# A change to a kernel

A Trainium2 kernel in raw Bass. Each change is traced through the code before it is run; then its result is given, and at the end why.

## The inputs

From the reference program:

~~~python
kernel_name = 'mk_seq_postln_d1_jaxref_r4_eec7fc'
_drawn_inputs = setup_inputs
def setup_inputs(seed: int=0):
    np.random.seed(seed)
    _w = jnp.asarray
    def _L0_attn_setup():
        import jax, jax.numpy as jnp
        import numpy as np
        B, T, C = (2, 512, 256)
        N_HEAD = 16
        HEAD_DIM = C // N_HEAD
        ATTN_MODE = 'local'
        LOCAL_ATTN_CTX = 64
        def build_mask(n, attn_mode, local_attn_ctx):
            i = jnp.arange(n)[:, None]
            j = jnp.arange(n)[None, :]
            causal = j <= i
            if attn_mode == 'all':
                return causal
            if attn_mode == 'local':
                return causal & (j >= i - local_attn_ctx)
            if attn_mode == 'strided':
                return causal & (j % local_attn_ctx == 0)
            raise ValueError(attn_mode)
        key = jax.random.key(seed)
        k1, k2, k3 = jax.random.split(key, 3)
        s = 0.02
        return {'x': jax.random.normal(k1, (B, T, C), dtype=jnp.float32), 'W_attn': jax.random.normal(k2, (C, 3 * C), dtype=jnp.float32) * s, 'b_attn': jnp.zeros((3 * C,), dtype=jnp.float32), 'W_proj': jax.random.normal(k3, (C, C), dtype=jnp.float32) * s, 'b_proj': jnp.zeros((C,), dtype=jnp.float32)}
    _L0_attn_in = _L0_attn_setup()
    def _L0_ffn_setup():
        import jax, jax.numpy as jnp
        import numpy as np
        LN_EPS = 1e-12
        key = jax.random.key(seed)
        ks = jax.random.split(key, 8)
        B, S, H, I, E = (4, 512, 256, 1024, 8)
        sH = 1.0 / np.sqrt(H)
        sI = 1.0 / np.sqrt(I)
        return {'hidden_states': jax.random.normal(ks[0], (B, S, H), dtype=jnp.float32), 'Wr': jax.random.uniform(ks[1], (E, H), jnp.float32, -sH, sH), 'W1': jax.random.uniform(ks[2], (E, H, I), jnp.float32, -sH, sH), 'b1': jax.random.uniform(ks[3], (E, I), jnp.float32, -sH, sH), 'Wo': jax.random.uniform(ks[4], (I, H), jnp.float32, -sI, sI), 'bo': jax.random.uniform(ks[5], (H,), jnp.float32, -sI, sI), 'gamma': jnp.ones((H,), jnp.float32), 'beta': jnp.zeros((H,), jnp.float32)}
    _L0_ffn_in = _L0_ffn_setup()
    _d = {'L0_attn_x': _L0_attn_in['x'], 'L0_attn_W_attn': _L0_attn_in['W_attn'], 'L0_attn_b_attn': _L0_attn_in['b_attn'], 'L0_attn_W_proj': _L0_attn_in['W_proj'], 'L0_attn_b_proj': _L0_attn_in['b_proj'], 'L0_ffn_Wr': _L0_ffn_in['Wr'], 'L0_ffn_W1': _L0_ffn_in['W1'], 'L0_ffn_b1': _L0_ffn_in['b1'], 'L0_ffn_Wo': _L0_ffn_in['Wo'], 'L0_ffn_bo': _L0_ffn_in['bo'], 'L0_ffn_gamma': _L0_ffn_in['gamma'], 'L0_ffn_beta': _L0_ffn_in['beta']}
    _x0 = _d['L0_attn_x']
    _d['L0_attn_x'] = jax.random.normal(jax.random.fold_in(jax.random.key(seed), 1), (2, 2048, 256), dtype=_x0.dtype)
    del _x0
    return _d
def setup_inputs(seed=0):
    import zlib
    import numpy as np
    out = dict(_drawn_inputs(seed))
    spreads = {'L0_attn_b_attn': (0.0, 0.1),
     'L0_attn_b_proj': (0.0, 0.1),
     'L0_ffn_gamma': (1.0, 0.2),
     'L0_ffn_beta': (0.0, 0.1)}
    factors = {'L0_attn_W_attn': 3.177, 'L0_ffn_b1': 8.0, 'L0_ffn_bo': 5.907}
    for name, (base, spread) in spreads.items():
        noise = np.random.default_rng([zlib.crc32(name.encode()), seed]).standard_normal(out[name].shape)
        drawn = base * np.exp(spread * noise) if base else spread * noise
        out[name] = jnp.asarray(drawn.astype(out[name].dtype))
    for name, factor in factors.items():
        out[name] = (out[name] * factor).astype(out[name].dtype)
    return out
~~~

## The kernel

This version passes the check below. Parts that the changes do not touch are left out, as marked.

~~~python
import concourse.bass as bass
from concourse import mybir
from contextlib import ExitStack
def attention_then_routed_ffn(
    nc: bass.Bass,
    x: bass.AP,
    w_attn: bass.AP,
    b_attn: bass.AP,
    w_proj: bass.AP,
    b_proj: bass.AP,
    w_router: bass.AP,
    w1: bass.AP,
# ... lines 13 to 18 left out
):
    f32, f16, bf16 = mybir.dt.float32, mybir.dt.float16, mybir.dt.bfloat16
# ... lines 21 to 23 left out
    AX = mybir.AxisListType
    P = 128
    B, T, C = x.shape
    E, _, I = w1.shape
    N = B * T
    HEADS = 16
    HD = C // HEADS
    BLK = 64
    SCALE = float(HD) ** -0.5
    TILES = N // P
    SEQ = T // P
    CC = C // P
    PAIRS = HEADS // 2
# ... lines 37 to 41 left out
    LEAD = 4
    VRING = 4
    VW = 3 * HD
    IC = I // P
    HALF = P // 2
    MIXED = E // 2
    SLOT_TILES = TILES + MIXED
    ENTRIES = TILES + 2 * MIXED
    SOURCES = 3 * E
# ... lines 51 to 53 left out
    W_UP = 64.0
    W_DOWN = 1.0 / W_UP
# ... lines 56 to 61 left out
    UNITS = E * CC
    assert UNITS * 2 == TILES and TILES % 2 == 0 and SLOT_TILES % 2 == 0 and LEAD % 2 == 0 and SEQ % 2 == 0
    x_rows = x.rearrange("b (t p) c -> (b t) p c", p=P)
# ... lines 65 to 69 left out
    def wait(eng, sem, count):
        if not isinstance(count, int) or count > 0:
            eng.wait_ge(sem, count)
    ctx = ExitStack()
    with ctx:
        def sb(name, shape, dt):
            return ctx.enter_context(nc.sbuf_tensor(name, shape, dt))
        def sem(name):
# ... lines 78 to 99 stand in the diff
        ident = sb("ident", [P, P], f32)
# ... lines 101 to 103 left out
        spread = sb("spread", [P, UNITS_T, P], f16)
        before = sb("before", [P, P], bf16)
# ... lines 106 to 113 stand in the diff
        ks = [sb(f"ks{k}", [P, 2, HEADS, 2 * P], f16) for k in range(2)]
        v_odd = [sb(f"v_odd{k}", [P, PAIRS, VW], f32) for k in range(VRING)]
        v_even = [sb(f"v_even{k}", [P, PAIRS, VW], f32) for k in range(VRING)]
# ... lines 117 to 128 left out
        attT = [sb(f"attT_{s}", [P, UNITS_T, BLK], f16) for s in ("hi", "lo")]
        y = sb("y", [P, C], f32)
        stats = sb("stats", [P, 6], f32)
# ... lines 132 to 150 stand in the diff
        pad_at = sb("pad_at", [1, E], i32)
        total = sb("total", [1, E], f32)
        thresholds = sb("thresholds", [1, E, 2 * TILES + 1], f32)
# ... lines 154 to 156 left out
        begin = sb("begin", [1, SOURCES + 1], f32)
# ... lines 158 to 204 left out
        ps = ctx.enter_context(nc.psum_tensor("ps", [P, 8, 512], f32))
        def ps_x(t):
# ... lines 207 to 222 stand in the diff
        ps_sx = [ps[:, 6 + k, 0:CC * P].rearrange("p (k t) -> p k t", k=CC) for k in range(2)]
# ... lines 224 to 230 stand in the diff
        vtop_ld = [sem(f"vtop_ld{k}") for k in range(2)]
        vlow_ld = [sem(f"vlow_ld{k}") for k in range(2)]
        w1_ld = [sem(f"w1_ld{k}") for k in range(2)]
        fill_st, pad_st = sem("fill_st"), sem("pad_st")
        disp_st = [sem(f"disp_st{k}") for k in range(2)]
        consts_done, consts_step, masks_done, zeros_done, less_step = sem("consts_done"), sem("consts_step"), sem("masks_done"), sem("zeros_done"), sem("less_step")
# ... lines 237 to 243 stand in the diff
        v_done, v_out = sem("v_done"), sem("v_out")
        s_done, mx_done, mxT_done, mxT_out = sem("s_done"), sem("mx_done"), sem("mxT_done"), sem("mxT_out")
        st_done, exp_done, pv_done = sem("st_done"), sem("exp_done"), sem("pv_done")
        rden_done, rdenh_done, rdenp_done, rdenT_done, rdenT_out, att_done = sem("rden_done"), sem("rdenh_done"), sem("rdenp_done"), sem("rdenT_done"), sem("rdenT_out"), sem("att_done")
# ... lines 248 to 259 stand in the diff
        xr_ld = [sem(f"xr_ld{k}") for k in range(2)]
# ... lines 261 to 269 left out
        QK_LOADS, ATTN_LOADS, SMALL_LOADS, FFN_LOADS = 2, 3, 2, 4
        QK_STORES, ROW_STORES = 6, 3
        N_CONSTS = 1
        def apart(eng):
            eng.wait_ge(attn_w_ld, 16 * ATTN_LOADS)
        def a_tile(t):
# ... lines 276 to 282 stand in the diff
            return sum(4 + 2 * (n > 0) for n in range(g % 2, g + 1, 2))
# ... lines 284 to 297 left out
        def entries(t):
            return [t] if t < TILES else [2 * t - TILES, 2 * t - TILES + 1]
        def landed(t):
            return sum(len(entries(n)) for n in range(t % 2, t + 1, 2))
# ... lines 302 to 313 stand in the diff
            sp.dma_start(bp[:, :], b_proj.unsqueeze(0).broadcast_to([P, C])).then_inc(attn_w_ld, 16)
            def constant_rows(k):
                sp.dma_start(qs[k][1:ALIGNED:2, :, :],
                             ident_w[0:STACK, :].unsqueeze(1).broadcast_to([STACK, HEADS, 2 * P])).then_inc(rows_st[k], 16)
# ... lines 318 to 335 left out
            def stacks_begin(g):
                k = g % 2
                sp.wait_ge(qk_st[k], 16 * QK_STORES * (g // 2 + 1))
                wait(sp, st_done, 4 * (2 * g - 2))
                q, new = stack_sources(g)
                sp.dma_start(qs[k][0:ALIGNED:2, :, :].rearrange("r (h m) n -> r h (m n)", m=CC),
                             q.rearrange("r h m n -> r h (m n)")).then_inc(stack_ld[k], 16)
                windows(g, 0, new)
            def stacks_end(g):
                k = g % 2
                q, new = stack_sources(g)
                windows(g, 1, new)
                sp.dma_start(ks[k][0:ALIGNED:2, 1, :, :].rearrange("r (h m) n -> r h (m n)", m=CC),
                             new.rearrange("r h m n -> r h (m n)")).then_inc(stack_ld[k], 16)
            for it in range(FIRST, LAST + 1):
                m = it
                if a_tile(m):
                    sp.wait_ge(v_out, m + 1)
                    wait(sp, pv_done, 4 * (m - VRING) + 4)
                    sp.dma_start(v_even[m % VRING][BLK:P, :, :], v_odd[m % VRING][0:BLK, :, :])\
                        .then_inc(vtop_ld[m % 2], 16)
                    if a_tile(m + 1):
# ... lines 358 to 363 stand in the diff
                    wait(sp, w1l_done, n - 1)
                    sp.dma_start(w1_in[:, cols], w1_units[n // 2][:, cols]).then_inc(w1_ld[n % 2], 16)
# ... lines 366 to 378 stand in the diff
                    sp.dma_start(slots[E * REGION:SLOTS, :].rearrange("(j p) c -> p j c", p=P),
                                 fill[:, :].unsqueeze(1).broadcast_to([P, E, ROW])).then_inc(fill_st, 16)
                if it == 4:
# ... lines 382 to 390 stand in the diff
                    for part in range(2):
# ... lines 392 to 433 left out
        def _(pool):
# ... lines 435 to 497 left out
            link(nc.gpsimd.affine_select(out=before[:, :], in_=ones_b[:, :], compare_op=ALU.is_ge, fill=0.0,
                                         base=-1, pattern=[[1, P]], channel_multiplier=-1))
# ... lines 500 to 506 stand in the diff
                           allow_small_or_imprecise_dtypes=True)
# ... lines 508 to 517 left out
            count_up(half_no[:, :], [[1, 2 * MIXED]], TILES)
            count_up(half_up[:, :].rearrange("p (t h) -> p t h", h=2), [[1, MIXED], [1, 2]])
# ... lines 520 to 526 stand in the diff
                    pool.wait_ge(slot_done, n + 1)
                    pool.wait_ge(x1_done, n + 1)
                    nc.gpsimd.indirect_dma_start(
                        out=slots, out_offset=bass.IndirectOffsetOnAxis(ap=slot_of[n % 2][:, :], axis=0),
                        in_=row[n % 2][:, :], in_offset=None, bounds_check=SLOTS - 1, oob_is_err=False)\
                        .then_inc(disp_st[n % 2], 16)
                n = it - 2
# ... lines 534 to 548 stand in the diff
                    wait(pool, number_done, n - 2)
                    nc.gpsimd.tensor_tensor(row[n % 2][:, C:ROW], row[n % 2][:, C:ROW], two_tiles[:, :], ALU.add)\
                        .then_inc(number_done, 1)
# ... lines 552 to 593 left out
        def _(act):
# ... lines 595 to 606 left out
            for it in range(FIRST, LAST + 1):
                def exps(step):
# ... lines 609 to 614 left out
                    nc.scalar.activation(probs[:, u, :, :, :], ps_t[step].rearrange("p (i e q) -> p i e q", i=STRIPS, e=2),
                                         ACT.Exp, scale=SCALE).then_inc(exp_done, 1)
                def maxima_rows(b):
                    q = qs[it // 2 % 2][ALIGNED:P, :, it % 2 * P + b * BLK:it % 2 * P + b * BLK + BLK]
                    nc.scalar.activation(q.rearrange("p (i h) n -> p i h n", i=STRIPS),
# ... lines 620 to 650 stand in the diff
# ... lines 651 to 672 left out
                if it == FIRST + 3:
# ... lines 674 to 682 stand in the diff
# ... lines 683 to 716 left out
        def _(dve):
            dve.wait_ge(ident_done, 1)
            nc.vector.tensor_reduce(less[:, :], ident[:, 1:P:4], AX.X, ALU.add).then_inc(less_step, 1)
# ... lines 720 to 725 stand in the diff
                nc.vector.scalar_tensor_tensor(wa[1][:, k, 0:2 * C], wa_in[:, k, 0:2 * C], W_UP, wa[0][:, k, 0:2 * C],
                                               ALU.mult, ALU.subtract)
            dve.wait_ge(whi_done, 2)
            nc.vector.scalar_tensor_tensor(bqk[32:33, :], bqk_in[:, :], W_UP, bqk[0:1, :],
                                           ALU.mult, ALU.subtract).then_inc(wlo_done, 1)
            for it in range(FIRST, LAST + 1):
                def maxima(step):
# ... lines 733 to 738 left out
# ... lines 739 to 753 stand in the diff
                    dve.wait_ge(bn_done, old + 1)
                    wait(dve, rstd_done, old)
                    nc.vector.bn_aggr(meanvar[:, :], stats[:, :]).then_inc(mv_done, 1)
# ... lines 757 to 763 left out
                if a_tile(done):
# ... lines 765 to 768 left out
                    dve.wait_ge(rden_done, done + 1)
                    nc.vector.tensor_copy(rden_hi[:, :], rden[:, :]).then_inc(rdenh_done, 1)
# ... lines 771 to 804 stand in the diff
                    piece, cols = done // 2, slice(done % 2 * I // 2, (done % 2 + 1) * I // 2)
                    dve.wait_ge(w1h_done, done + 1)
# ... lines 807 to 813 left out
                if a_tile(new):
                    dve.wait_ge(qkh_done, new + 1)
                    wait(dve, qk_st[new // 2 % 2], 16 * QK_STORES * (new // 4))
                    hi, lo = (qk[new // 2 % 2][s][:, :, :, new % 2 * P:new % 2 * P + P].rearrange("p w m t -> p (w m) t")
                              for s in range(2))
# ... lines 819 to 850 stand in the diff
                                                   wo[0][:, wo_piece(it), :], ALU.mult, ALU.subtract).then_inc(wlo_done, 1)
            step = [0]
            def link(ins):
# ... lines 854 to 860 stand in the diff
                                         thresholds[:, :, :], ALU.is_gt))
            link(nc.vector.tensor_tensor(full_runs, total[:, :].unsqueeze(2).broadcast_to([1, E, TILES]),
# ... lines 863 to 955 left out
        def _(pe):
# ... lines 957 to 968 left out
            for it in range(FIRST, LAST + 1):
# ... lines 970 to 995 left out
                def scores_t(step):
# ... lines 997 to 1007 left out
                    for i in range(STRIPS):
                        for e in range(2):
                            at = i * P + e * BLK
# ... lines 1011 to 1017 stand in the diff
                    c, b, u = unit(step)
                    pe.wait_ge(exp_done, 4 * done + step + 1)
# ... lines 1020 to 1034 left out
                    last.then_inc(pv_done, 1)
                scores(0)
                scores(1)
# ... lines 1038 to 1047 stand in the diff
                values(1)
                for t in turned(it):
                    pe.wait_ge(xin_ld[t % 3], 16 * (t // 3 + 1))
                    if t >= LEAD:
                        pe.wait_ge(qkh_done, t)
                        pe.wait_ge(qkl_done, t)
# ... lines 1054 to 1080 stand in the diff
                    for m in range(CC):
                        last = nc.tensor.transpose(ps_mx[:, :, m, :], mx[it % 2][:, :], ident_b[:, :])
                    last.then_inc(mxT_done, 1)
                def queries_keys(ms):
# ... lines 1085 to 1093 left out
                    for m in ms:
# ... lines 1095 to 1097 left out
                        last = product(dst, [(wa[0][:, k, cols], wa[1][:, k, cols]) for k in range(CC)],
                                       [(xT[new % 4][0][:, k, :], xT[new % 4][1][:, k, :]) for k in range(CC)], start=False)
                    if ms[-1] == 2 * CC - 1:
                        last.then_inc(qk_done, 1)
# ... lines 1102 to 1108 stand in the diff
                            last = mm(ps_rden[r, u, :], spread[:, u, r], rden_parts[:, :], start=True, stop=True,
                                      tile_position=(0, 32 * i), skip_group_check=True)
                    last.then_inc(rdenT_done, 1)
                if it < 0:
# ... lines 1113 to 1139 stand in the diff
                    pe.wait_ge(xa_ld[p], 16 * landed(j + 2))
                    wait(pe, sl_done, j + 1)
                    for k in range(CC):
                        last = nc.tensor.transpose(ps_sx[p][:, k, :], xa[p][:, k * P:(k + 1) * P], ident[:, :])
# ... lines 1144 to 1209 left out
~~~

## The check

Each version is built for the chip and then run in the instruction-level simulator with its race detector on. The run must end, and the outputs must be finite and agree with the reference within bounds. A version can fail by a data race, a semaphore race, a deadlock, NaN or inf, wrong values, a read of memory that it has not written, or a refusal by the build. The simulator fills memory that was never written with NaN and refuses most reads of bytes that still belong to an earlier tile.

## Change 1, to the kernel above

~~~diff
--- before.py
+++ after.py
@@ -78,22 +78,26 @@
             return ctx.enter_context(nc.semaphore(name))
         wa_in = sb("wa_in", [P, CC, 3 * C], f32)
         bqk_in = sb("bqk_in", [1, 2 * C], f32)
-        wa = [sb(f"wa_{s}", [P, CC, 3 * C], f16) for s in ("hi", "lo")]
-        wp = [sb(f"wp_{s}", [P, CC, C], f16) for s in ("hi", "lo")]
+        wa = [sb(f"wa_{s}", [P, CC, 3 * C + E], f16) for s in ("hi", "lo")]
+        wp = [sb(f"wp_{s}", [P, CC, C + E], f16) for s in ("hi", "lo")]
         wo = [sb(f"wo_{s}", [P, IC, C], f16) for s in ("hi", "lo")]
         w1s = [sb(f"w1_{s}", [P, UNITS, I], f16) for s in ("hi", "lo")]
         w1_in = sb("w1_in", [P, I], f32)
         wp_in = w1s[1][:, UNITS - 5, :].bitcast(f32).rearrange("p (k c) -> p k c", c=C)
+        wpT = w1s[1][:, UNITS - 6, :].bitcast(f32).rearrange("p (c r) -> p c r", c=CC)
+        bvT, bpT = (w1s[1][:, UNITS - 7, n * 2 * C:(n + 1) * 2 * C].bitcast(f32).rearrange("p (k t) -> p k t", k=CC)
+                    for n in range(2))
         wo_in = w1s[1][:, UNITS - 4:UNITS, :].rearrange("p u i -> p (u i)").bitcast(f32).rearrange("p (k c) -> p k c", c=C)
         bqk = sb("bqk", [P, 2 * C], f16)
         ones16 = sb("ones16", [P, P], f16)
         bv = sb("bv", [P, C], f32)
-        bv_up = sb("bv_up", [P, C], f32)
         bp = sb("bp", [P, C], f32)
         past_bias = sb("past_bias", [P, 2, C], f32)
         bo, bet = past_bias[:, 0, :], past_bias[:, 1, :]
         gam = sb("gam", [P, C], f32)
         wr_in = sb("wr_in", [E, C], f32)
+        wr_mean = sb("wr_mean", [E, 1], f32)
+        lb = sb("lb", [P, E], f32)
         wrT = sb("wrT", [P, CC, E], f32)
         b1_in = sb("b1_in", [E * IC, P], f32)
         b1T = sb("b1T", [P, E * IC], f32)
@@ -106,8 +110,10 @@
         ones_b = sb("ones_b", [P, P], bf16)
         fill = sb("fill", [P, ROW], f32)
         power, zero, eps_outer, eps_ffn = (sb(n, [P, 1], f32) for n in ("power", "zero", "eps_outer", "eps_ffn"))
-        xin = [sb(f"xin{k}", [P, C], f32) for k in range(3)]
-        xres = [sb(f"xres{k}", [P, C], f32) for k in range(2)]
+        XRING = 9
+        xin = [sb(f"xin{k}", [P, C], f32) for k in range(6)]
+        wa_room = wa_in[:, :, :].rearrange("p k n -> p (k n)")
+        xin = [b[:, :] for b in xin] + [wa_room[:, k * C:(k + 1) * C] for k in range(XRING - 6)]
         xT = [[sb(f"xT{k}_{s}", [P, CC, P], f16) for s in ("hi", "lo")] for k in range(4)]
         qk = [[sb(f"qk{k}_{s}", [P, 2, CC, 2 * P], f16) for s in ("hi", "lo")] for k in range(2)]
         qs = [sb(f"qs{k}", [P, HEADS, 2 * P], f16) for k in range(2)]
@@ -132,19 +138,20 @@
         meanvar = sb("meanvar", [P, 2], f32)
         veps = sb("veps", [P, 1], f32)
         rstd = sb("rstd", [P, 1], f32)
-        x1T = sb("x1T", [P, CC, P], f32)
+        less_mean = sb("less_mean", [P, 1], f32)
+        shift_by = sb("shift_by", [P, 1], f32)
         row = [sb(f"row{k}", [P, ROW], f32) for k in range(2)]
         two_tiles = sb("two_tiles", [P, 1], f32)
+        lx = sb("lx", [P, 4, E], f32)
         logits = sb("logits", [P, E], f32)
         desc = sb("desc", [P, E], f32)
         top = sb("top", [P, 1], f32)
         pick = sb("pick", [P, E], f32)
         first = sb("first", [P, 1], f32)
         onehot = sb("onehot", [P, E], bf16)
-        next_slot = sb("next_slot", [P, E], f32)
-        place = sb("place", [P, E], f32)
+        place = [sb(f"place{k}", [P, 2, E], f32) for k in range(2)]
+        next_slot = place[1 - TILES % 2][:, 1, :]
         placed = sb("placed", [P, E], f32)
-        slot_f = sb("slot_f", [P, 1], f32)
         slot_of = [sb(f"slot_of{k}", [P, 1], i32) for k in range(2)]
         region_at = sb("region_at", [1, E], f32)
         table_in = sb("table_in", [1, 1], f32)
@@ -207,16 +214,19 @@
             return ps[:, 0 if t >= LEAD else 4 + t % 2, 0:CC * P].rearrange("p (k t) -> p k t", k=CC)
         def ps_qk(t):
             return ps[:, 6 if t < LEAD and t % 2 else 0, :].rearrange("p (w m t) -> p w m t", w=2, m=CC)
-        ps_x1 = ps[:, 1, 0:CC * P].rearrange("p (k t) -> p k t", k=CC)
-        ps_proj = ps[:, 1, 0:C]
-        ps_v = ps[:, 1, 0:C]
+        ps_proj = ps[:, 1, 0:C + E]
+        ps_v = ps[:, 1, 0:C + E]
         ps_s = [ps[:, k, :] for k in (2, 5, 2, 3)]
         ps_t = [ps[:, k, :] for k in (4, 5, 3, 4)]
         ps_num = ps[:, 6, 0:UNITS_T * BLK].rearrange("p (u q) -> p u q", u=UNITS_T)
         ps_den = ps[:, 6, 448:448 + BLK]
         ps_rden = ps[:, 7, 0:UNITS_T * BLK].rearrange("p (u q) -> p u q", u=UNITS_T)
-        ps_lg = ps[:, 7, 0:E]
-        ps_rank = ps[:, 7, 0:2 * E]
+        ps_rank = ps[:, 7, C:C + 2 * E].rearrange("p (a e) -> p a e", a=2)
+        ps_wpT = ps[:, 2, :].rearrange("p (c r) -> p c r", c=CC)
+        ps_bT = [ps[:, b, 0:C].rearrange("p (k t) -> p k t", k=CC) for b in (3, 2)]
+        ps_bp = ps[:, 3, C:2 * C]
+        ps_wr = ps[:, 7, 320:320 + CC * E].rearrange("p (k e) -> p k e", k=CC)
+        ps_lb = ps[:, 7, 384:384 + E]
         ps_mx = ps[0:P - ALIGNED, 2, 0:P].bitcast(bf16).rearrange("p (e m n) -> p e m n", e=2, m=CC)
         ps_h = [ps[:, 2 * k:2 * k + 2, :] for k in range(2)]
         ps_y = [ps[:, 4 + k, 0:C] for k in range(2)]
@@ -224,7 +234,6 @@
         qk_w_ld, v_w_ld, attn_w_ld = sem("qk_w_ld"), sem("v_w_ld"), sem("attn_w_ld")
         small_ld, ffn_w_ld = sem("small_ld"), sem("ffn_w_ld")
         xin_ld = [sem(f"xin_ld{k}") for k in range(3)]
-        xres_ld = [sem(f"xres_ld{k}") for k in range(2)]
         rows_st = [sem(f"rows_st{k}") for k in range(2)]
         qk_st = [sem(f"qk_st{k}") for k in range(2)]
         stack_ld = [sem(f"stack_ld{k}") for k in range(2)]
@@ -237,7 +246,8 @@
         ident_done, bqk_clear = sem("ident_done"), sem("bqk_clear")
         last_done = sem("last_done")
         window_done = [sem(f"window_done{k}") for k in range(2)]
-        whi_done, wlo_done, bvup_done = sem("whi_done"), sem("wlo_done"), sem("bvup_done")
+        whi_done, wlo_done = sem("whi_done"), sem("wlo_done")
+        centre_step, turned_out, bias_done, lb_done = sem("centre_step"), sem("turned_out"), sem("bias_done"), sem("lb_done")
         setupT_done, setupT_out = sem("setupT_done"), sem("setupT_out")
         xT_done, xh_done, xl_done = sem("xT_done"), sem("xh_done"), sem("xl_done")
         qk_done, qkh_done, qkl_done = sem("qk_done"), sem("qkh_done"), sem("qkl_done")
@@ -248,12 +258,12 @@
         ah_done, al_done = sem("ah_done"), sem("al_done")
         proj_done, xrb_done, y_done = sem("proj_done"), sem("xrb_done"), sem("y_done")
         bn_done, mv_done, rstd_done = sem("bn_done"), sem("mv_done"), sem("rstd_done")
-        x1_done, number_done, x1T_done, x1T_out = sem("x1_done"), sem("number_done"), sem("x1T_done"), sem("x1T_out")
-        lg_done, lg_out = sem("lg_done"), sem("lg_out")
+        x1_done, number_done, shift_done = sem("x1_done"), sem("number_done"), sem("shift_done")
+        lx_done, lg_done = sem("lx_done"), sem("lg_done")
         w1h_done, w1l_done = sem("w1h_done"), sem("w1l_done")
         top_done, pick_done, first_done, onehot_done = sem("top_done"), sem("pick_done"), sem("first_done"), sem("onehot_done")
-        rank_done, place_done, next_done, placed_done = sem("rank_done"), sem("place_done"), sem("next_done"), sem("placed_done")
-        slotf_done, slot_done, pads_known = sem("slotf_done"), sem("slot_done"), sem("pads_known")
+        rank_done, place_done, placed_done = sem("rank_done"), sem("place_done"), sem("placed_done")
+        slot_done, pads_known = sem("slot_done"), sem("pads_known")
         table_step, bases_known, slots_known = sem("table_step"), sem("bases_known"), sem("slots_known")
         number_out = sem("number_out")
         xa_ld = [sem(f"xa_ld{k}") for k in range(2)]
@@ -276,7 +286,7 @@
             return 0 <= t < TILES
         def upto(t):
             return min(t + 1, TILES)
-        FIRST, LAST = -LEAD, TILES + 3
+        FIRST, LAST = -LEAD, TILES + 2
         def unit(step):
             return step % CC, step // CC, 2 * (step % CC) + step // CC
         def stack_loads(g):
@@ -302,12 +312,12 @@
         block = ctx.enter_context(nc.Block())
         @block.sync
         def _(sp):
-            sp.dma_start(xin[0][:, :], x_rows[0]).then_inc(xin_ld[0], 16)
+            sp.dma_start(xin[0], x_rows[0]).then_inc(xin_ld[0], 16)
             w_attn_in = w_attn.rearrange("(k p) n -> p k n", p=P)
             sp.dma_start(wa_in[:, :, 0:2 * C], w_attn_in[:, :, 0:2 * C]).then_inc(qk_w_ld, 16)
             sp.dma_start(bqk_in[:, :], b_attn[0:2 * C].unsqueeze(0)).then_inc(qk_w_ld, 16)
             for k in range(1, 3):
-                sp.dma_start(xin[k][:, :], x_rows[k]).then_inc(xin_ld[k], 16)
+                sp.dma_start(xin[k], x_rows[k]).then_inc(xin_ld[k], 16)
             sp.dma_start(wa_in[:, :, 2 * C:3 * C], w_attn_in[:, :, 2 * C:3 * C]).then_inc(v_w_ld, 16)
             sp.dma_start(bv[:, :], b_attn[2 * C:3 * C].unsqueeze(0).broadcast_to([P, C])).then_inc(attn_w_ld, 16)
             sp.dma_start(wp_in, w_proj.rearrange("(k p) n -> p k n", p=P)).then_inc(attn_w_ld, 16)
@@ -358,6 +368,12 @@
                         wait(sp, pv_done, 4 * (m + 1 - VRING) + 4)
                         sp.dma_start(v_even[(m + 1) % VRING][0:BLK, :, :], v_odd[m % VRING][BLK:P, :, :])\
                             .then_inc(vlow_ld[(m + 1) % 2], 16)
+                if it % 2 == 0 and a_tile(it + 2):
+                    stacks_begin((it + 2) // 2)
+                    if it < 0:
+                        stacks_end((it + 2) // 2)
+                if it % 2 == 1 and it > 0 and a_tile(it + 1):
+                    stacks_end((it + 1) // 2)
                 n = it
                 if a_tile(n):
                     cols = slice(n % 2 * I // 2, (n % 2 + 1) * I // 2)
@@ -366,13 +382,10 @@
                 n = it + LEAD + 2
                 if a_tile(n) and n > 2:
                     wait(sp, xT_done, n - 2)
-                    sp.dma_start(xin[n % 3][:, :], x_rows[n]).then_inc(xin_ld[n % 3], 16)
-                if it % 2 == 0 and a_tile(it + 2):
-                    stacks_begin((it + 2) // 2)
-                    if it < 0:
-                        stacks_end((it + 2) // 2)
-                if it % 2 == 1 and it > 0 and a_tile(it + 1):
-                    stacks_end((it + 1) // 2)
+                    wait(sp, y_done, n + 1 - XRING)
+                    if 6 <= n < XRING:
+                        sp.wait_ge(wlo_done, 2)
+                    sp.dma_start(xin[n % XRING], x_rows[n]).then_inc(xin_ld[n % 3], 16)
                 if it == FIRST + 2:
                     constant_rows(1)
                 if it == 2:
@@ -382,9 +395,6 @@
                     sp.dma_start(wo_in, w_out.rearrange("(k p) n -> p k n", p=P)).then_inc(ffn_w_ld, 16)
                     for dst, src in ((bo, b_out), (gam[:, :], gamma), (bet, beta)):
                         sp.dma_start(dst, src.unsqueeze(0).broadcast_to([P, C])).then_inc(ffn_w_ld, 16)
-                if a_tile(it):
-                    wait(sp, y_done, it - 1)
-                    sp.dma_start(xres[it % 2][:, :], x_rows[it]).then_inc(xres_ld[it % 2], 16)
                 n = it + LEAD
                 if n % 2 == 1 and a_tile(n):
                     g = n // 2
@@ -500,7 +510,7 @@
             for k in range(2):
                 nc.gpsimd.iota(row[k][:, C:ROW], pattern=[[0, 1]], base=k * P, channel_multiplier=1,
                                allow_small_or_imprecise_dtypes=True)
-            for start in (next_slot[:, :], region_at[:, :], begin[:, 0:E]):
+            for start in (place[1][:, 1, :], region_at[:, :], begin[:, 0:E]):
                 nc.gpsimd.iota(start, pattern=[[REGION, E]], base=0, channel_multiplier=0,
                                allow_small_or_imprecise_dtypes=True)
             nc.gpsimd.iota(desc[:, :], pattern=[[-1, E]], base=E, channel_multiplier=0,
@@ -520,7 +530,7 @@
             count_up(second[:, :].rearrange("p (t h) -> p t h", h=2), [[0, MIXED], [HALF, 2]]).then_inc(consts_done, 1)
             pool.wait_ge(attn_w_ld, 16 * ATTN_LOADS)
             for it in range(FIRST, LAST + 1):
-                n = it - 4
+                n = it - 3
                 if a_tile(n):
                     apart(pool)
                     wait(pool, number_done, n - 1)
@@ -534,15 +544,20 @@
                 if a_tile(n):
                     pool.wait_ge(mv_done, n + 1)
                     wait(pool, x1_done, n)
+                    nc.gpsimd.tensor_tensor(less_mean[:, :], zero[:, :], meanvar[:, 0:1], ALU.subtract)
                     nc.gpsimd.tensor_tensor(veps[:, :], meanvar[:, 1:2], eps_outer[:, :], ALU.add)\
                         .then_inc(veps_done, 1)
                     pool.wait_ge(veps_done, n + 1)
                     nc.gpsimd.tensor_tensor(rstd[:, :], veps[:, :], power[:, :], ALU.pow).then_inc(rstd_done, 1)
+                    pool.wait_ge(rstd_done, n + 1)
+                    nc.gpsimd.tensor_tensor(shift_by[:, :], less_mean[:, :], rstd[:, :], ALU.mult)\
+                        .then_inc(shift_done, 1)
                 n = it - 1
                 if a_tile(n):
-                    pool.wait_ge(xres_ld[n % 2], 16 * (n // 2 + 1))
-                    nc.gpsimd.tensor_tensor(xres[n % 2][:, :], xres[n % 2][:, :], bp[:, :], ALU.add)\
-                        .then_inc(xrb_done, 1)
+                    if n == 0:
+                        pool.wait_ge(bias_done, 1)
+                    pool.wait_ge(xT_done, n + 1)
+                    nc.gpsimd.tensor_tensor(xin[n % XRING], xin[n % XRING], bp[:, :], ALU.add).then_inc(xrb_done, 1)
                 n = it - 2
                 if a_tile(n) and n >= 2:
                     wait(pool, disp_st[n % 2], 16 * (n // 2))
@@ -620,31 +635,41 @@
                                          ps_mx.rearrange("p e m n -> p (e m) n").unsqueeze(1)
                                          .broadcast_to([P - ALIGNED, STRIPS, 2 * CC, BLK]),
                                          ACT.Copy, scale=1.0 / ONE).then_inc(mxT_out, 1)
-                new, old, routed = it + LEAD, it - 2, it - 3
+                new, old = it + LEAD, it - 2
                 for t in turned(it):
                     act.wait_ge(xT_done, t + 1)
                     wait(act, v_done, t - 3)
                     nc.scalar.activation(xT[t % 4][0][:, :, :], ps_x(t), ACT.Copy).then_inc(xh_done, 1)
-                if a_tile(routed):
-                    act.wait_ge(lg_done, routed + 1)
-                    wait(act, onehot_done, routed)
-                    nc.scalar.activation(logits[:, :], ps_lg, ACT.Copy).then_inc(lg_out, 1)
                 if it == FIRST + 1:
                     act.wait_ge(v_w_ld, 16)
                     nc.scalar.activation(wa[0][:, :, 2 * C:3 * C], wa_in[:, :, 2 * C:3 * C], ACT.Copy, scale=W_UP)\
                         .then_inc(whi_done, 1)
                 if it == FIRST + 2:
                     act.wait_ge(setupT_done, 1)
-                    nc.scalar.activation(wrT[:, :, :], ps[:, 1, 0:CC * E].rearrange("p (k e) -> p k e", k=CC), ACT.Copy)
+                    ps_wrT = ps[:, 1, 0:CC * E].rearrange("p (k e) -> p k e", k=CC)
+                    nc.scalar.activation(wa[0][:, :, 3 * C:3 * C + E], ps_wrT, ACT.Copy, scale=W_UP)
+                    nc.scalar.activation(wrT[:, :, :], ps_wrT, ACT.Copy)
                     nc.scalar.activation(b1T[:, :], ps[:, 1, P:P + E * IC], ACT.Copy).then_inc(setupT_out, 1)
+                if it == FIRST + 3:
+                    act.wait_ge(setupT_done, 3)
+                    nc.scalar.activation(wp[0][:, :, C:C + E], ps_wr, ACT.Copy, scale=W_UP)
                     act.wait_ge(attn_w_ld, 16 * ATTN_LOADS)
-                    nc.scalar.activation(bv_up[:, :], bv[:, :], ACT.Copy, scale=W_UP).then_inc(bvup_done, 1)
-                if it == FIRST + 3:
-                    nc.scalar.activation(wp[0][:, :, :], wp_in, ACT.Copy, scale=W_UP).then_inc(whi_done, 1)
+                    nc.scalar.activation(wp[0][:, :, 0:C], wp_in, ACT.Copy, scale=W_UP).then_inc(whi_done, 1)
                 if wo_piece(it):
                     act.wait_ge(ffn_w_ld, 16 * FFN_LOADS)
                     nc.scalar.activation(wo[0][:, wo_piece(it), :], wo_in[:, wo_piece(it), :], ACT.Copy, scale=W_UP)\
                         .then_inc(whi_done, 1)
+                if a_tile(it + 1):
+                    m = it + 1
+                    act.wait_ge(v_done, m + 1)
+                    if m == 0:
+                        act.wait_ge(consts_done, N_CONSTS)
+                    wait(act, pv_done, 4 * (m - VRING) + 4)
+                    wait(act, vtop_ld[m % 2], 16 * ((m - VRING) // 2 + 1))
+                    wait(act, vlow_ld[(m + 1) % 2], 16 * ((m - VRING) // 2 + 1))
+                    nc.scalar.activation(
+                        v_odd[m % VRING][:, :, :].rearrange("p s (e d) -> p s e d", d=HD)[:, :, 0:3:2, :],
+                        ps_v[:, 0:C].rearrange("p (s e d) -> p s e d", e=2, d=HD), ACT.Copy).then_inc(v_out, 1)
                 cur = a_tile(it)
                 if cur:
                     act.wait_ge(mxT_done, it + 1)
@@ -674,9 +699,11 @@
                     window_rows(1, 0)
                     window_rows(1, 1)
                 if a_tile(old):
-                    act.wait_ge(x1T_done, old + 1)
-                    wait(act, lg_done, old)
-                    nc.scalar.activation(x1T[:, :, :], ps_x1, ACT.Copy).then_inc(x1T_out, 1)
+                    act.wait_ge(y_done, old + 1)
+                    act.wait_ge(shift_done, old + 1)
+                    wait(act, disp_st[old % 2], 16 * (old // 2))
+                    nc.scalar.activation(row[old % 2][:, 0:C], y[:, :], ACT.Identity, bias=shift_by[:, :], scale=rstd[:, :])\
+                        .then_inc(x1_done, 1)
                 if cur:
                     exps(2)
                     exps(3)
@@ -720,6 +747,12 @@
             dve.wait_ge(less_step, 1)
             nc.vector.tensor_scalar(less[:, :], less[:, :], -1.0, None, ALU.mult).then_inc(less_step, 1)
             dve.wait_ge(less_step, 2)
+            dve.wait_ge(small_ld, 16 * SMALL_LOADS)
+            nc.vector.tensor_reduce(wr_mean[:, :], wr_in[:, :], AX.X, ALU.add).then_inc(centre_step, 1)
+            dve.wait_ge(centre_step, 1)
+            nc.vector.tensor_scalar(wr_mean[:, :], wr_mean[:, :], 1.0 / C, None, ALU.mult).then_inc(centre_step, 1)
+            dve.wait_ge(centre_step, 2)
+            nc.vector.tensor_scalar(wr_in[:, :], wr_in[:, :], wr_mean[:, :], None, ALU.subtract).then_inc(centre_step, 1)
             nc.vector.memset(ks[0][0:ALIGNED, 0, :, 0:BLK], 0.0).then_inc(zeros_done, 1)
             dve.wait_ge(whi_done, 1)
             for k in range(CC):
@@ -739,15 +772,22 @@
                     nc.vector.tensor_reduce(mx[it % 2][:, at:at + STRIPS],
                                             ps_s[step].rearrange("p (i k) -> p i k", k=P), AX.X, ALU.max)\
                         .then_inc(mx_done, 1)
-                new, done, old, routed = it + LEAD, it - 1, it - 2, it - 3
+                new, done, old = it + LEAD, it - 1, it - 2
+                def router_x(m):
+                    dve.wait_ge(v_out, m + 1)
+                    wait(dve, lg_done, m - 3)
+                    nc.vector.tensor_tensor(lx[:, m % 4, :], ps_v[:, C:C + E], lb[:, :], ALU.add).then_inc(lx_done, 1)
                 maxima(0)
                 maxima(1)
                 if a_tile(old):
                     dve.wait_ge(proj_done, old + 1)
                     dve.wait_ge(xrb_done, old + 1)
                     wait(dve, x1_done, old)
-                    nc.vector.scalar_tensor_tensor(y[:, :], ps_proj, W_DOWN, xres[old % 2][:, :],
+                    nc.vector.scalar_tensor_tensor(y[:, :], ps_proj[:, 0:C], W_DOWN, xin[old % XRING],
                                                    ALU.mult, ALU.add).then_inc(y_done, 1)
+                    dve.wait_ge(lx_done, old + 1)
+                    wait(dve, pick_done, old)
+                    nc.vector.tensor_tensor(logits[:, :], ps_proj[:, C:C + E], lx[:, old % 4, :], ALU.add).then_inc(lg_done, 1)
                     dve.wait_ge(y_done, old + 1)
                     nc.vector.bn_stats(stats[:, :], y[:, :]).then_inc(bn_done, 1)
                     apart(dve)
@@ -771,34 +811,18 @@
                     dve.wait_ge(rdenh_done, done + 1)
                     nc.vector.scalar_tensor_tensor(rden_parts[:, :], rden_hi[:, :], less[:, :], rden[:, :],
                                                    ALU.mult, ALU.add).then_inc(rdenp_done, 1)
-                if a_tile(it + 1):
-                    m = it + 1
-                    dve.wait_ge(v_done, m + 1)
-                    if m == 0:
-                        dve.wait_ge(bvup_done, 1)
-                    wait(dve, pv_done, 4 * (m - VRING) + 4)
-                    wait(dve, vtop_ld[m % 2], 16 * ((m - VRING) // 2 + 1))
-                    wait(dve, vlow_ld[(m + 1) % 2], 16 * ((m - VRING) // 2 + 1))
-                    nc.vector.tensor_tensor(
-                        v_odd[m % VRING][:, :, :].rearrange("p s (e d) -> p s e d", d=HD)[:, :, 0:3:2, :],
-                        ps_v.rearrange("p (s e d) -> p s e d", e=2, d=HD),
-                        bv_up[:, :].rearrange("p (s e d) -> p s e d", e=2, d=HD), ALU.add).then_inc(v_out, 1)
+                if a_tile(it + 1) and it + 1 > 0:
+                    router_x(it + 1)
                 if a_tile(old):
-                    dve.wait_ge(rstd_done, old + 1)
-                    wait(dve, x1T_done, old - 1)
-                    wait(dve, disp_st[old % 2], 16 * (old // 2))
-                    nc.vector.tensor_scalar(row[old % 2][:, 0:C], y[:, :], meanvar[:, 0:1], rstd[:, :],
-                                            ALU.subtract, ALU.mult).then_inc(x1_done, 1)
-                if a_tile(routed):
-                    dve.wait_ge(lg_out, routed + 1)
+                    dve.wait_ge(lg_done, old + 1)
                     nc.vector.tensor_reduce(top[:, :], logits[:, :], AX.X, ALU.max).then_inc(top_done, 1)
-                    dve.wait_ge(top_done, routed + 1)
+                    dve.wait_ge(top_done, old + 1)
                     nc.vector.scalar_tensor_tensor(pick[:, :], logits[:, :], top[:, :], desc[:, :],
                                                    ALU.is_equal, ALU.mult).then_inc(pick_done, 1)
-                    dve.wait_ge(pick_done, routed + 1)
+                    dve.wait_ge(pick_done, old + 1)
                     nc.vector.tensor_reduce(first[:, :], pick[:, :], AX.X, ALU.max).then_inc(first_done, 1)
-                    dve.wait_ge(first_done, routed + 1)
-                    wait(dve, rank_done, routed)
+                    dve.wait_ge(first_done, old + 1)
+                    wait(dve, rank_done, old)
                     nc.vector.tensor_scalar(onehot[:, :], desc[:, :], first[:, :], None, ALU.is_equal)\
                         .then_inc(onehot_done, 1)
                 if a_tile(done):
@@ -819,32 +843,47 @@
                     nc.vector.scalar_tensor_tensor(lo, ps_qk(new).rearrange("p w m t -> p (w m) t"), W_DOWN, hi,
                                                    ALU.mult, ALU.subtract)\
                         .then_inc(qkl_done, 1)
-                if a_tile(routed):
-                    dve.wait_ge(rank_done, routed + 1)
-                    wait(dve, next_done, routed)
-                    nc.vector.tensor_tensor(place[:, :], ps_rank[:, 0:E], next_slot[:, :], ALU.add)\
+                if a_tile(old):
+                    dve.wait_ge(rank_done, old + 1)
+                    nc.vector.tensor_tensor(place[old % 2][:, :, :], ps_rank,
+                                            place[1 - old % 2][:, 1:2, :].broadcast_to([P, 2, E]), ALU.add)\
                         .then_inc(place_done, 1)
-                    nc.vector.tensor_tensor(next_slot[:, :], ps_rank[:, E:2 * E], next_slot[:, :], ALU.add)\
-                        .then_inc(next_done, 1)
-                    dve.wait_ge(place_done, routed + 1)
-                    dve.wait_ge(onehot_done, routed + 1)
-                    nc.vector.tensor_tensor(placed[:, :], place[:, :], onehot[:, :], ALU.mult).then_inc(placed_done, 1)
-                    dve.wait_ge(placed_done, routed + 1)
-                    nc.vector.tensor_reduce(slot_f[:, :], placed[:, :], AX.X, ALU.add).then_inc(slotf_done, 1)
+                    dve.wait_ge(place_done, old + 1)
+                    dve.wait_ge(onehot_done, old + 1)
+                    nc.vector.tensor_tensor(placed[:, :], place[old % 2][:, 0, :], onehot[:, :], ALU.mult)\
+                        .then_inc(placed_done, 1)
                     apart(dve)
-                    dve.wait_ge(slotf_done, routed + 1)
-                    wait(dve, disp_st[routed % 2], 16 * (routed // 2))
-                    nc.vector.tensor_copy(slot_of[routed % 2][:, :], slot_f[:, :]).then_inc(slot_done, 1)
+                    dve.wait_ge(placed_done, old + 1)
+                    wait(dve, disp_st[old % 2], 16 * (old // 2))
+                    nc.vector.tensor_reduce(slot_of[old % 2][:, :], placed[:, :], AX.X, ALU.max).then_inc(slot_done, 1)
                 if it == FIRST + 1:
                     dve.wait_ge(whi_done, 3)
                     for k in range(CC):
                         last = nc.vector.scalar_tensor_tensor(wa[1][:, k, 2 * C:3 * C], wa_in[:, k, 2 * C:3 * C], W_UP,
                                                               wa[0][:, k, 2 * C:3 * C], ALU.mult, ALU.subtract)
                     last.then_inc(wlo_done, 1)
+                if it == FIRST + 2:
+                    dve.wait_ge(setupT_out, 1)
+                    nc.vector.scalar_tensor_tensor(wa[1][:, :, 3 * C:3 * C + E],
+                                                   ps[:, 1, 0:CC * E].rearrange("p (k e) -> p k e", k=CC), W_UP,
+                                                   wa[0][:, :, 3 * C:3 * C + E], ALU.mult, ALU.subtract).then_inc(wlo_done, 1)
+                    dve.wait_ge(setupT_done, 2)
+                    nc.vector.tensor_copy(wpT, ps_wpT)
+                    nc.vector.tensor_copy(bvT, ps_bT[0]).then_inc(turned_out, 1)
                 if it == FIRST + 3:
+                    dve.wait_ge(setupT_done, 3)
+                    nc.vector.tensor_tensor(bp[:, :], ps_bp, bp[:, :], ALU.add).then_inc(bias_done, 1)
                     dve.wait_ge(whi_done, 4)
-                    nc.vector.scalar_tensor_tensor(wp[1][:, :, :], wp_in, W_UP, wp[0][:, :, :],
+                    nc.vector.scalar_tensor_tensor(wp[1][:, :, C:C + E], ps_wr, W_UP, wp[0][:, :, C:C + E],
+                                                   ALU.mult, ALU.subtract)
+                    nc.vector.scalar_tensor_tensor(wp[1][:, :, 0:C], wp_in, W_UP, wp[0][:, :, 0:C],
                                                    ALU.mult, ALU.subtract).then_inc(wlo_done, 1)
+                    dve.wait_ge(setupT_done, 4)
+                    nc.vector.tensor_copy(bpT, ps_bT[1]).then_inc(turned_out, 1)
+                    dve.wait_ge(setupT_done, 5)
+                    nc.vector.tensor_scalar(lb[:, :], ps_lb, W_UP, None, ALU.mult).then_inc(lb_done, 1)
+                    dve.wait_ge(lb_done, 1)
+                    router_x(0)
                 if wo_piece(it):
                     dve.wait_ge(whi_done, 5 + it - WO_AT)
                     nc.vector.scalar_tensor_tensor(wo[1][:, wo_piece(it), :], wo_in[:, wo_piece(it), :], W_UP,
@@ -854,7 +893,7 @@
                 step[0] += 1
                 ins.then_inc(table_step, 1)
                 dve.wait_ge(table_step, step[0])
-            dve.wait_ge(next_done, TILES)
+            dve.wait_ge(place_done, TILES)
             nc.vector.tensor_copy(pad_at[:, :], next_slot[0:1, :]).then_inc(pads_known, 1)
             link(nc.vector.tensor_tensor(total[:, :], next_slot[0:1, :], region_at[:, :], ALU.subtract))
             link(nc.vector.tensor_tensor(over, total[:, :].unsqueeze(2).broadcast_to([1, E, 2 * TILES + 1]),
@@ -1011,7 +1050,7 @@
                             last = mm(ps_t[step][:, at:at + BLK], keys(it, c, i, e, b), queries(it, c, i, e, b),
                                       start=i + e == 0 and not first, stop=i + e == STRIPS, skip_group_check=True)
                     last.then_inc(st_done, 1)
-                done, old, routed, new = it - 1, it - 2, it - 3, it + LEAD
+                done, old, new = it - 1, it - 2, it + LEAD
                 def values(step):
                     if not a_tile(done):
                         return
@@ -1038,10 +1077,10 @@
                 values(0)
                 if a_tile(old):
                     pe.wait_ge(al_done, old + 1)
-                    wait(pe, x1T_out, old)
                     wait(pe, v_out, upto(it))
+                    wait(pe, lx_done, upto(it))
                     if old == 0:
-                        pe.wait_ge(wlo_done, 3)
+                        pe.wait_ge(wlo_done, 4)
                     product(ps_proj, [tuple(attT[s][:, 2 * c:2 * c + 2, :].rearrange("p b q -> p (b q)") for s in range(2))
                                       for c in range(CC)],
                             [(wp[0][:, c, :], wp[1][:, c, :]) for c in range(CC)]).then_inc(proj_done, 1)
@@ -1054,27 +1093,18 @@
                     else:
                         wait(pe, xl_done, t - 1)
                     for k in range(CC):
-                        last = nc.tensor.transpose(ps_x(t)[:, k, :], xin[t % 3][:, k * P:(k + 1) * P], ident[:, :])
+                        last = nc.tensor.transpose(ps_x(t)[:, k, :], xin[t % XRING][:, k * P:(k + 1) * P], ident[:, :])
                     last.then_inc(xT_done, 1)
-                if a_tile(routed):
-                    pe.wait_ge(x1T_out, routed + 1)
-                    wait(pe, rdenT_out, upto(it - 2))
-                    wait(pe, next_done, routed)
-                    for k in range(CC):
-                        last = mm(ps_lg, x1T[:, k, :], wrT[:, k, :], start=k == 0, stop=k == CC - 1)
-                    last.then_inc(lg_done, 1)
                 scores(2)
                 scores(3)
                 values(2)
                 if a_tile(it + 1):
                     m = it + 1
                     if m == 0:
-                        pe.wait_ge(consts_done, N_CONSTS)
-                        pe.wait_ge(setupT_out, 1)
-                        pe.wait_ge(wlo_done, 2)
-                    wait(pe, y_done, old + 1)
+                        pe.wait_ge(wlo_done, 3)
+                    wait(pe, lg_done, old + 1)
                     product(ps_v, [(xT[m % 4][0][:, k, :], xT[m % 4][1][:, k, :]) for k in range(CC)],
-                            [(wa[0][:, k, 2 * C:3 * C], wa[1][:, k, 2 * C:3 * C]) for k in range(CC)]).then_inc(v_done, 1)
+                            [(wa[0][:, k, 2 * C:3 * C + E], wa[1][:, k, 2 * C:3 * C + E]) for k in range(CC)]).then_inc(v_done, 1)
                 values(3)
                 if a_tile(it):
                     pe.wait_ge(mx_done, 4 * it + 4)
@@ -1102,7 +1132,7 @@
                 queries_keys((0, 1, 2))
                 if a_tile(done):
                     pe.wait_ge(rdenp_done, done + 1)
-                    wait(pe, lg_out, routed + 1)
+                    wait(pe, place_done, old)
                     for u in range(UNITS_T):
                         for i in range(STRIPS):
                             r = slice(32 * i, 32 * i + 32)
@@ -1113,27 +1143,47 @@
                     queries_keys((3,))
                 if it == FIRST:
                     pe.wait_ge(small_ld, 16 * SMALL_LOADS)
+                    pe.wait_ge(centre_step, 3)
                     for k in range(CC):
                         nc.tensor.transpose(ps[:, 1, k * E:(k + 1) * E], wr_in[:, k * P:(k + 1) * P], ident[0:E, 0:E])
                     nc.tensor.transpose(ps[:, 1, P:P + E * IC], b1_in[:, :], ident[0:E * IC, 0:E * IC])\
                         .then_inc(setupT_done, 1)
+                if it == FIRST + 2:
+                    pe.wait_ge(attn_w_ld, 16 * ATTN_LOADS)
+                    for c in range(CC):
+                        for k in range(CC):
+                            nc.tensor.transpose(ps_wpT[:, c, k * P:(k + 1) * P], wp_in[:, k, c * P:(c + 1) * P], ident[:, :])
+                    for k in range(CC):
+                        last = nc.tensor.transpose(ps_bT[0][:, k, :], bv[:, k * P:(k + 1) * P], ident[:, :])
+                    last.then_inc(setupT_done, 1)
+                if it == FIRST + 3:
+                    pe.wait_ge(turned_out, 1)
+                    pe.wait_ge(setupT_out, 1)
+                    for k in range(CC):
+                        for c in range(CC):
+                            mm(ps_wr[:, k, :], wpT[:, c, k * P:(k + 1) * P], wrT[:, c, :], start=c == 0, stop=c == CC - 1)
+                    for k in range(CC):
+                        last = mm(ps_bp, bvT[:, k, :], wp_in[:, k, :], start=k == 0, stop=k == CC - 1)
+                    last.then_inc(setupT_done, 1)
+                    pe.wait_ge(bias_done, 1)
+                    for k in range(CC):
+                        last = nc.tensor.transpose(ps_bT[1][:, k, :], bp[:, k * P:(k + 1) * P], ident[:, :])
+                    last.then_inc(setupT_done, 1)
+                    pe.wait_ge(turned_out, 2)
+                    for k in range(CC):
+                        last = mm(ps_lb, bpT[:, k, :], wrT[:, k, :], start=k == 0, stop=k == CC - 1)
+                    last.then_inc(setupT_done, 1)
                 scores_t(0)
                 scores_t(1)
                 if it >= 0:
                     queries_keys((3,))
-                if a_tile(old):
-                    pe.wait_ge(x1_done, old + 1)
-                    pe.wait_ge(v_out, upto(it + 1))
-                    for k in range(CC):
-                        last = nc.tensor.transpose(ps_x1[:, k, :], row[old % 2][:, k * P:(k + 1) * P], ident[:, :])
-                    last.then_inc(x1T_done, 1)
                 scores_t(2)
                 scores_t(3)
-                if a_tile(routed):
-                    pe.wait_ge(onehot_done, routed + 1)
-                    wait(pe, rdenT_out, upto(done))
-                    mm(ps_rank[:, 0:E], before[:, :], onehot[:, :], start=True, stop=True)
-                    mm(ps_rank[:, E:2 * E], ones_b[:, :], onehot[:, :], start=True, stop=True).then_inc(rank_done, 1)
+                if a_tile(old):
+                    pe.wait_ge(onehot_done, old + 1)
+                    pe.wait_ge(rdenT_out, upto(done))
+                    mm(ps_rank[:, 0, :], before[:, :], onehot[:, :], start=True, stop=True)
+                    mm(ps_rank[:, 1, :], ones_b[:, :], onehot[:, :], start=True, stop=True).then_inc(rank_done, 1)
             TURNS, AHEAD = 17, 3
             def body3(j, p, load, up, down, norm, emit):
                 if load:
~~~

### Trace

1. Hunks in order.
- Buffers: `wa` and `wp` gain E columns. `wpT`, `bvT`, `bpT` alias `w1s[1]` units 10 and 9. `bv_up`, `xres`, `x1T`, `slot_f` go. `xin` becomes a ring of 9, three entries inside `wa_in`. `place` doubles, `lx` has four slots.
- PSUM: bank 1 `ps_proj`/`ps_v` widen to 264; `ps_rank` moves to bank 7 columns 256..271; setup views use banks 2, 3, 7.
- Semaphores: `centre_step`, `turned_out`, `bias_done`, `lb_done`, `shift_done`, `lx_done` are new.
- LAST falls to TILES+2.
- SP: stack loads move earlier, `xin` loads use the ring, `xres` loads go.
- Pool: dispatch at `it - 3`, `shift_by`, residual add into `xin`.
- ACT: router and folded weight copies, V evacuation, normalised row.
- DVE: router centring, `router_x`, logits in the same iteration, one place add, direct integer slot.
- PE: folded setup products, wider V and projection, no x1 transposes.

2. Constants: TILES=32, E=8, CC=2, UNITS=16, UNITS_T=4 (as `attT` and `ps_rden` use it). Large allocations per partition: `xin` +3072, `xres` -2048, `bv_up` -1024, `x1T` -1024; small ones add a few hundred bytes. Growth is not a concern.

3. Can a `xin` slot be refilled early? Load n=9 goes to slot 0 after `wait(sp, y_done, n + 1 - XRING)` = 1, so the residual of tile 0 has been read, and `xT_done` >= 7. Last load, n=31: slot 4, `y_done` >= 23, the count after tile 22, which held slot 4. At trip `it` the wait is for `y_done` it-2, which DVE reaches in trip it-1. No cycle.

4. Do two loads share `xin_ld[n % 3]` in flight? Load n waits `xT_done` >= n-2, hence tile n-3 was transposed, after PE met that load's full count. One load per semaphore is outstanding, which meets the Trainium skill's DMA rule of one semaphore per in-flight slot.

5. Is `wa_in` dead when tiles 6..8 land in its first 768 columns? `if 6 <= n < XRING: sp.wait_ge(wlo_done, 2)`. The second increment follows the V-column subtraction, which waited for `whi_done` 3; the earlier QK readers precede it on DVE and ACT. All readers are past. Tile 6 loads at it=0.

6. The pool adds `bp` into `xin[n % XRING]` after `xT_done` n+1, and for n=0 after `bias_done`. y reads it after `xrb_done`. PE reads raw x, then the add, then y: ordered.

7. Setup on PE at it=-2: `wp_in` transposes to bank 2, `bv` to bank 3; scores start at it=0, so those banks are idle. DVE copies both, `turned_out`=1. At it=-1 PE waits `turned_out` 1 and `setupT_out` 1, writes `ps_wr` (bank 7) and `ps_bp` (bank 3, columns 256..511), `setupT_done`=3. ACT reads bank 7 while DVE reads bank 3. DVE touches `ps_wr` only after `whi_done` 4. Could `ps_lb` collide in bank 7? It waits `turned_out` 2, which DVE issues after its `ps_wr` read. The Trainium skill's PSUM page says start clears bits, not data, so sequential groups are safe.

8. Is the it=-1 chain a cycle? PE's V product for tile 0 precedes the setup block and waits `wlo_done` 3, given by DVE at it=-2. ACT waits `setupT_done` 3, then does V evacuation and later rows. PE's 3 needs only trip -2 results plus queries that precede it. DVE reaches `bias_done` after ACT passes; PE then gives 4, DVE `turned_out` 2, PE 5, DVE `lb_done`, `router_x(0)` after `v_out` 1. No loop appears.

9. Aliases: unit 10 is 1024 f16 = 512 f32 = [2,256]; unit 9 splits into two of [2,128]. `w1s[1]` piece 9 is written at done=18, long after use. No overlap.

10. Bank 1 steady state at it=5: projection of tile 3 waits `v_out` 6 and `lx_done` 6, so both readers of V tile 5 are finished. V tile 6 waits `lg_done` 4; logits follow y on DVE, so both projection reads are complete. ACT reads V first, DVE's `router_x` waits `v_out`. No two engines meet in the bank. At setup DVE reads bank 1 only after `setupT_out`, and V(0) waits `wlo_done` 3.

11. `lx[m % 4]`: writing m needs `lg_done` m-3, so tile m-4 has been consumed. Tile 0 is written in the setup block, tile 1 at it=0. Closed.

12. Bank 7: `ps_rden` holds columns 0..255. `wait(pe, place_done, old)` before `ps_rden` orders it after the previous rank read; `pe.wait_ge(rdenT_out, upto(done))` orders the rank writes after the reciprocal read. At it=2 these are 0 and 2; at it=33 they are 31 and 32. Disjoint in time.

13. `place`: tile 0 uses `place[1][:, 1, :]`, seeded by the pool's iota under that view. Tile 31 writes `place[1]`, and `next_slot` is `place[1 - 0][:, 1, :]`, the same bytes. `slot_of` takes a max of nonnegative values with one selected entry, so the integer result is exact and no low-precision sum occurs. `place` has one PSUM input.

14. Row path: pool computes -mean and rstd, then their product; ACT writes y*rstd - mean*rstd after `y_done`, `shift_done`, `disp_st`. `meanvar` rewrite waits `rstd_done`, which follows the pool's mean read; y rewrite waits `x1_done`; `shift_by` rewrite waits `x1_done` n. Each rewrite is covered. Dispatch of tile 31 is at it=34=LAST.

15. Values. Removing the V bias is balanced by bp += bv·W_proj, as normalised weights sum to one. Logits become 64·(y·(wr - mean wr)); layer norm's shift and positive scale cannot change the argmax. ACT multiplies wr and `ps_wr` by W_UP, and DVE `ps_lb` likewise, so all three terms share a factor. f16 hi/lo pairs replace an fp32 product; near-ties could flip, but the pairs keep about 21 bits.

16. PE no longer waits `consts_done`. Who covers `ident_b`, `spread`, `before`? ACT waits it before V(0); DVE's `router_x(0)` waits `v_out`, so `mx_done` carries it, and the first PE use of `ident_b` follows `mx_done`. The others follow `v_out`.

17. Two unseen points. DVE now waits `small_ld` at its start, and the issue lines of those loads are left out. `wlo_done` has one more increment before the `wo` pieces, and a later PE wait, if one counts it, is left out. The printed waits move to 3 and 4; nothing printed contradicts them.

18. Weighing: no printed fault was found. The riskiest new access is the refill of `xin` with its `wa_in` tail, closed by `wait(sp, y_done, n + 1 - XRING)` and `sp.wait_ge(wlo_done, 2)`. What remains is near-tie routing and step 17's unseen lines. The forecast is a pass.

Verdict before the run: it passes the check (chance of passing: 79 in 100).

### Result

The version passed the check. It also gave the right result on a Trainium2 chip.

## Why change 1 passed

A near version failed with a data race:

~~~text
PsumBankConflict: PSUM bank conflict (core 0): DVE READ(ps) and the earlier Activation READ(ps) both use PSUM bank 1, partitions 0-31, and nothing orders them: the earlier instruction is Activation instruction #37 and engine DVE is only synchronized with Activation instructions through #36.
Prior Instruction I-4310 : ACT Activation wait:S[v_done]>=2 out=[dt.float32@v_odd1_set:[[384, 128], [48, 8], [32, 2], [1, 16]]] in=[dt.float32@ps_set+512:[[4096, 128], [1, 256]], 0, 1, 0] func=ActivationFunctionType.Copy  update:S[v_out]++1
[cut]
~~~

From that version to this one:

~~~diff
--- before.py
+++ after.py
@@ -775,5 +775,5 @@
                 new, done, old = it + LEAD, it - 1, it - 2
                 def router_x(m):
-                    dve.wait_ge(v_done, m + 1)
+                    dve.wait_ge(v_out, m + 1)
                     wait(dve, lg_done, m - 3)
                     nc.vector.tensor_tensor(lx[:, m % 4, :], ps_v[:, C:C + E], lb[:, :], ALU.add).then_inc(lx_done, 1)
@@ -1133,5 +1133,5 @@
                 if a_tile(done):
                     pe.wait_ge(rdenp_done, done + 1)
-                    wait(pe, rdenT_out, done)
+                    wait(pe, place_done, old)
                     for u in range(UNITS_T):
                         for i in range(STRIPS):
@@ -1182,5 +1182,5 @@
                 if a_tile(old):
                     pe.wait_ge(onehot_done, old + 1)
-                    wait(pe, place_done, old)
+                    pe.wait_ge(rdenT_out, upto(done))
                     mm(ps_rank[:, 0, :], before[:, :], onehot[:, :], start=True, stop=True)
                     mm(ps_rank[:, 1, :], ones_b[:, :], onehot[:, :], start=True, stop=True).then_inc(rank_done, 1)
~~~

Moving V's evacuation from DVE to ACT, with `router_x` new on DVE, gives each V product in bank 1 two readers. `ps_v` and `ps_proj` both lie in `ps[:, 1, 0:C + E]`. ACT copies `ps_v[:, 0:C]`, and DVE's `router_x` adds `lb` to `ps_v[:, C:C + E]`. The columns are disjoint, but the bank and partitions are the same.

The line that keeps them apart is `dve.wait_ge(v_out, m + 1)`: `v_out` is incremented by the ACT copy itself, so DVE reads only after that copy completes. In the near version `router_x` waited for `v_done`, as the ACT copy does, so the matmul released both readers together. The message shows this: the ACT copy into `v_odd1` waits `v_done` >= 2, updates `v_out`, and conflicts with a DVE read of bank 1. The DVE instruction is not named; it is likely `router_x(1)`. The other two hunks change waits around bank 7, which the message does not name.

The rule is in the message and in the Trainium skill's PSUM page: two engines may not touch one bank and quadrant at once, reads included. The page measured `PSUM_COLLISION` for ScalarE reads against VectorE reads; no chip run of the near version is shown.

In the kernel before the change, DVE alone read `ps_v`. In the steady state, later writers of bank 1 in this loop are held by `wait(pe, lx_done, upto(it))` and `wait(pe, lg_done, old + 1)`.

The trace in hindsight. The forecast was right. Step 10 decided it: "ACT reads V first, DVE's `router_x` waits `v_out`" is the ordering the near version lacked.

Step 12 is false where it says "at it=33 they are 31 and 32". At it=33 `done` is 32, so `if a_tile(done)` skips the `place_done` wait; its last use is at it=32, with value 30. Only the `rdenT_out` wait of 32 is met at it=33. The conclusion on bank 7 stands, since no `ps_rden` write occurs on that trip.

Step 17 rested on left-out lines, the `small_ld` issue and later `wlo_done` waits; the pass settles both, and the near-tie doubt of step 15 for this input.

To carry over. When a change moves one reader of a PSUM bank to another engine, check that the two readers are ordered by a completion of one of them, since a shared wait on the producing matmul leaves ScalarE and VectorE free to collide even on disjoint columns.
